# A change to a kernel

A Trainium2 kernel in Tile for eight cores. Each change is traced through the code before it is run; then its result is given, and at the end why.

## The inputs

From the reference program:

~~~python
kernel_name = 'mk_adj_resnorm_d2_adj_256_4a4ca0'
~~~

The reference program's inputs, by name, type and shape, before any split over the cores:

~~~text
x: bfloat16 [64, 256, 256]
adj: bfloat16 [64, 256, 256]
L0_gnn_W: bfloat16 [256, 256]
L0_gnn_b: bfloat16 [256]
L0_gnn_alpha: bfloat16 [1]
L1_gnn_w_se: bfloat16 [3, 256]
L1_gnn_b_se: bfloat16 [3]
L1_gnn_conv1_w: bfloat16 [256, 256, 1]
L1_gnn_bn1_g: bfloat16 [256]
L1_gnn_bn1_b: bfloat16 [256]
L1_gnn_bn1_m: bfloat16 [256]
L1_gnn_bn1_v: bfloat16 [256]
L1_gnn_conv2_w: bfloat16 [256, 256, 17]
L1_gnn_bn2_g: bfloat16 [256]
L1_gnn_bn2_b: bfloat16 [256]
L1_gnn_bn2_m: bfloat16 [256]
L1_gnn_bn2_v: bfloat16 [256]
L1_gnn_w_msg: bfloat16 [256, 256]
L1_gnn_b_msg: bfloat16 [256]
L1_gnn_w_ih: bfloat16 [768, 512]
L1_gnn_b_ih: bfloat16 [768]
L1_gnn_w_hh: bfloat16 [768, 256]
L1_gnn_b_hh: bfloat16 [768]
~~~

## The kernel

This version passes the check below.

~~~python
from concourse import mybir
import concourse.bass as bass
from concourse.libnrt import CoreAddress, get_dma_mask_from_physical, logical_to_physical_core_id
from concourse.masks import make_identity
BF = mybir.dt.bfloat16
F32 = mybir.dt.float32
ALU = mybir.AluOpType
ACT = mybir.ActivationFunctionType
AX = mybir.AxisListType
def input_shard_spec():
    ax = ("core_a", "core_b", "hbm")
    return {"x": (ax, None, None), "adj": (ax, None, None), "L1_gnn_conv2_w": (None, "hbm", None)}
def chip_cores(arm):
    first = arm.logical - arm.logical % 8
    return [logical_to_physical_core_id(first + r, arm.node_id_4, trn_type="TRN2") for r in range(8)]
def kernel(tc, ins, outs):
    nc = tc.nc
    V, S, G, T = nc.vector, nc.scalar, nc.gpsimd, nc.tensor
    out = outs[0]
    NB = 8
    from contextlib import ExitStack
    with ExitStack() as es:
        cp = es.enter_context(tc.tile_pool(name="const", bufs=1))
        bp = es.enter_context(tc.tile_pool(name="big", bufs=1))
        op = es.enter_context(tc.tile_pool(name="over", bufs=1))
        wp = es.enter_context(tc.tile_pool(name="wqp", bufs=1))
        sh = es.enter_context(tc.tile_pool(name="shared", bufs=1))
        wk = es.enter_context(tc.tile_pool(name="work", bufs=2))
        sp = es.enter_context(tc.tile_pool(name="small", bufs=3))
        ps = es.enter_context(tc.tile_pool(name="ps", bufs=4, space=bass.MemoryType.PSUM))
        pc = es.enter_context(tc.tile_pool(name="pc", bufs=2, space=bass.MemoryType.PSUM))
        pst = es.enter_context(tc.tile_pool(name="pst", bufs=2, space=bass.MemoryType.PSUM))
        def pbank(shape):
            return ps.tile(shape, F32, name="pb", tag="pb")
        def cbank(shape):
            return pc.tile(shape, F32, name="pc", tag="pc")
        def pbt(shape):
            return pst.tile(shape, BF, name="pt", tag="pt")
        pid = nc.sync.partition_id()
        x_sb = op.tile([128, 16, 256], BF, name="x_sb", offset=0)
        adj_sb = op.tile([128, 16, 256], BF, name="adj_sb", offset=8192)
        def load_pair(g):
            for eng, dst, src in ((nc.sync, adj_sb, ins["adj"]), (nc.scalar, x_sb, ins["x"])):
                eng.dma_start(
                    out=dst[:, 4 * g : 4 * g + 4, :].rearrange("p (b t) m -> p b (t m)", t=2),
                    in_=src[2 * g : 2 * g + 2].rearrange("b (p t) m -> p b (t m)", t=2),
                )
        load_pair(0)
        W_raw = sh.tile([128, 2, 256], BF, name="W_raw", offset=0)
        w1_raw = sh.tile([128, 2, 256], BF, name="w1_raw", offset=1024)
        wm_raw = sh.tile([128, 2, 256], BF, name="wm_raw", offset=2048)
        whh_raw = sh.tile([128, 6, 256], BF, name="whh_raw", offset=3072)
        wih_raw = sh.tile([128, 6, 512], BF, name="wih_raw", offset=6144)
        w2_raw = sh.tile([128, 2, 128 * 17], BF, name="w2_raw", offset=12288)
        al_b = cp.tile([128, 1], BF, name="al_b")
        nc.sync.dma_start(out=al_b[:], in_=ins["L0_gnn_alpha"][:].partition_broadcast(128))
        nc.sync.dma_start(out=W_raw[:], in_=ins["L0_gnn_W"].rearrange("(c p) f -> p c f", p=128))
        b_bc = cp.tile([128, 256], BF, name="b_bc")
        nc.scalar.dma_start(out=b_bc[:], in_=ins["L0_gnn_b"][:].partition_broadcast(128))
        v2row = cp.tile([4, 128], BF, name="v2row")
        for i, nm in enumerate(("bn2_g", "bn2_v")):
            nc.sync.dma_start(out=v2row[2 * i : 2 * i + 2, :], in_=ins["L1_gnn_" + nm].rearrange("(c p) -> c p", p=128))
        load_pair(1)
        nw = 127 * 17 + 5
        nc.sync.dma_start(
            out=w2_raw[:, :, 0:nw],
            in_=ins["L1_gnn_conv2_w"].rearrange("(c p) f k -> p c (f k)", p=128)[:, :, bass.ds((pid // 2) * 4, nw)],
        )
        load_pair(2)
        nc.sync.dma_start(out=wm_raw[:], in_=ins["L1_gnn_w_msg"].rearrange("(c p) f -> p c f", p=128))
        nc.sync.dma_start(out=w1_raw[:], in_=ins["L1_gnn_conv1_w"].rearrange("(c p) f o -> p c (f o)", p=128))
        ident = cp.tile([128, 128], BF, name="ident")
        make_identity(nc, ident[:])
        ones_r = cp.tile([1, 128], BF, name="ones_r")
        V.memset(ones_r[:], 1.0)
        ones_c = cp.tile([128, 1], BF, name="ones_c")
        V.memset(ones_c[:], 1.0)
        mhalf = cp.tile([128, 4], F32, name="mhalf")
        V.memset(mhalf[:], -0.5)
        vrow = cp.tile([32, 128], BF, name="vrow")
        V.memset(vrow[:], 0.0)
        nc.sync.dma_start(
            out=adj_sb[:, 12:16, :].rearrange("p (b t) m -> p b (t m)", t=2),
            in_=ins["adj"][6:8].rearrange("b (p t) m -> p b (t m)", t=2),
        )
        nc.sync.dma_start(
            out=x_sb[:, 12:16, :].rearrange("p (b t) m -> p b (t m)", t=2),
            in_=ins["x"][6:8].rearrange("b (p t) m -> p b (t m)", t=2),
        )
        vo = {}
        r0 = 0
        for nm, c in (
            ("bn1_g", 2),
            ("bn2_g", 2),
            ("bn1_b", 2),
            ("bn2_b", 2),
            ("bn1_m", 2),
            ("bn2_m", 2),
            ("bn1_v", 2),
            ("bn2_v", 2),
            ("b_ih", 6),
            ("b_hh", 6),
        ):
            nc.sync.dma_start(out=vrow[r0 : r0 + c, :], in_=ins["L1_gnn_" + nm].rearrange("(c p) -> c p", p=128))
            vo[nm] = r0
            r0 += c
        wse_raw = cp.tile([3, 256], BF, name="wse_raw")
        nc.sync.dma_start(out=wse_raw[:], in_=ins["L1_gnn_w_se"][:, :])
        bm_bc = cp.tile([128, 256], BF, name="bm_bc")
        nc.sync.dma_start(out=bm_bc[:], in_=ins["L1_gnn_b_msg"][:].partition_broadcast(128))
        bm_row = cp.tile([1, 259], BF, name="bm_row")
        nc.sync.dma_start(out=bm_row[:, 256:259], in_=ins["L1_gnn_b_se"][:].unsqueeze(0))
        nc.sync.dma_start(out=whh_raw[:], in_=ins["L1_gnn_w_hh"].rearrange("(c p) f -> p c f", p=128))
        nc.sync.dma_start(out=wih_raw[:], in_=ins["L1_gnn_w_ih"].rearrange("(c p) f -> p c f", p=128))
        al = cp.tile([128, 1], F32, name="al")
        V.tensor_scalar(al[:], al_b[:], 1e-10, None, ALU.max)
        adjT = bp.tile([128, NB, 2, 256], BF, name="adjT")
        x1T = bp.tile([128, 2, NB, 256], BF, name="x1T")
        hP = bp.tile([128, 2, 2, NB, 2, 68], BF, name="hP")
        msg = bp.tile([128, 16, 256], BF, name="msg")
        nmpT = op.tile([128, NB, 2, 256], BF, name="nmpT", offset=0)
        cvT = op.tile([128, NB, 2, 256], BF, name="cvT", offset=8192)
        hPz = hP[:].rearrange("p i e b t c -> p (i e b t) c")
        G.memset(hPz[:, :, 0:2], 0.0)
        G.memset(hPz[:, :, 66:68], 0.0)
        FL = [cp.tile([128, 2, 4, 32], BF, name="FL%d" % g) for g in range(2)]
        FR = [cp.tile([128, 2, 4, 32], BF, name="FR%d" % g) for g in range(2)]
        for g in range(2):
            G.memset(FL[g][:], 0.0)
            G.memset(FR[g][:], 0.0)
            G.memset(FL[g][:, :, :, 14:16], 1.0)
            G.memset(FR[g][:, :, :, 12:14], 1.0)
        def wtrans(raw, oc_n, ic_n, nm, eng):
            t = cp.tile([128, ic_n, oc_n * 128], BF, name=nm)
            step = 2 if oc_n == 2 else 1
            for i0 in range(0, ic_n, step):
                p = pbt([128, step, oc_n * 128])
                for i in range(step):
                    ic = i0 + i
                    for oc in range(oc_n):
                        T.transpose(p[:, i, oc * 128 : oc * 128 + 128], raw[:, oc, ic * 128 : ic * 128 + 128], ident[:])
                if eng is S:
                    S.copy(out=t[:, i0 : i0 + step, :], in_=p[:])
                else:
                    V.tensor_copy(out=t[:, i0 : i0 + step, :], in_=p[:])
            return t
        def wturn(raw, ic_n, nm, oc_n=6):
            t = cp.tile([128, ic_n, oc_n * 128], BF, name=nm)
            blocks = [(ic, oc) for ic in range(ic_n) for oc in range(oc_n)]
            tf = t[:].rearrange("p i f -> p (i f)")
            for k in range(0, len(blocks), 4):
                p = cbank([128, 512])
                for j, (ic, oc) in enumerate(blocks[k : k + 4]):
                    T.matmul(
                        p[:, j * 128 : j * 128 + 128],
                        lhsT=raw[:, oc, ic * 128 : ic * 128 + 128],
                        rhs=ident2[:],
                        start=True,
                        stop=True,
                    )
                S.copy(out=tf[:, k * 128 : k * 128 + 512], in_=p[:])
            return t
        s2 = cp.tile([128, 2], F32, name="s2")
        deg = cp.tile([128, 16], F32, name="deg")
        dinv = cp.tile([128, 16], F32, name="dinv")
        sqd = cp.tile([128, 16], F32, name="sqd")
        asq = cp.tile([128, 16], F32, name="asq")
        def col(t, j):
            return t[:, j : j + 1]
        st = {g: {} for g in range(4)}
        def l0_t(g):
            pt = pbt([128, 2, 2, 256])
            for b in range(2):
                for mc in range(2):
                    for c in range(2):
                        src = adj_sb[:, 4 * g + 2 * b + c, :].rearrange("p (m t) -> p t m", t=2)[:, mc]
                        T.transpose(pt[:, b, mc, c * 128 : c * 128 + 128], src, ident[:])
            st[g]["pt"] = pt
        def l0_e(g, eng):
            dst = adjT[:, 2 * g : 2 * g + 2]
            if eng is S:
                S.copy(out=dst, in_=st[g]["pt"][:])
            else:
                V.tensor_copy(out=dst, in_=st[g]["pt"][:])
        def l0_deg(g):
            d0 = cbank([128, 4])
            for j in range(4):
                b, c = divmod(j, 2)
                for mc in range(2):
                    T.matmul(
                        d0[:, j : j + 1],
                        lhsT=adjT[:, 2 * g + b, mc, c * 128 : c * 128 + 128],
                        rhs=ones_c[:],
                        start=mc == 0,
                        stop=mc == 1,
                    )
            st["d0", g] = d0
        def l0_inv(g):
            sl = slice(4 * g, 4 * g + 4)
            d0 = sp.tile([128, 4], F32, name="d0")
            V.tensor_copy(out=d0[:], in_=st["d0", g][:])
            V.scalar_tensor_tensor(deg[:, sl], d0[:], 0.0, d0[:], ALU.is_equal, ALU.add)
            G.tensor_tensor(dinv[:, sl], deg[:, sl], mhalf[:], ALU.pow)
            V.tensor_scalar(asq[:, sl], deg[:, sl], al[:], None, ALU.mult)
        def l0_ds(g):
            sl = slice(4 * g, 4 * g + 4)
            V.tensor_tensor(sqd[:, sl], deg[:, sl], dinv[:, sl], ALU.mult)
            dS = wk.tile([128, 4, 128], BF, name="dS")
            for j in range(4):
                if g < 2:
                    S.activation(dS[:, j, :], ident[:], ACT.Copy, scale=col(sqd, 4 * g + j))
                else:
                    G.tensor_scalar(dS[:, j, :], ident[:], col(sqd, 4 * g + j), None, ALU.mult)
            st[g]["dS"] = dS
        def l0_xs(g):
            for j in range(4 * g, 4 * g + 4):
                V.tensor_scalar(x_sb[:, j, :], x_sb[:, j, :], col(dinv, j), None, ALU.mult)
        def l0_a(g, js=range(4)):
            if js[0] == 0:
                st[g]["aD"] = wk.tile([128, 4, 128], BF, name="aD", bufs=3)
            aD = st[g]["aD"]
            for j in js:
                jj = 4 * g + j
                b, c = divmod(j, 2)
                V.scalar_tensor_tensor(
                    aD[:, j, :],
                    ident[:],
                    col(asq, jj),
                    adjT[:, 2 * g + b, c, c * 128 : c * 128 + 128],
                    ALU.mult,
                    ALU.add,
                )
        def l0_xb(g):
            sl = slice(4 * g, 4 * g + 4)
            xb = wk.tile([128, 4, 256], BF, name="xb")
            (G if g else V).tensor_tensor(xb[:], x_sb[:, sl, :], b_bc[:].unsqueeze(1).broadcast_to((128, 4, 256)), ALU.add)
            st[g]["xb"] = xb
        def l0_b(g, mid=None):
            s = st[g]
            hTs = []
            for b in range(2):
                if b and mid:
                    mid()
                p = pbank([128, 2, 256])
                for fc in range(2):
                    for nb in range(2):
                        for mc in range(2):
                            rhs = (
                                s["aD"][:, 2 * b + mc, :]
                                if mc == nb
                                else adjT[:, 2 * g + b, mc, nb * 128 : nb * 128 + 128]
                            )
                            T.matmul(
                                p[:, fc, nb * 128 : nb * 128 + 128],
                                lhsT=x_sb[:, 4 * g + 2 * b + mc, fc * 128 : fc * 128 + 128],
                                rhs=rhs,
                                start=mc == 0,
                                stop=mc == 1,
                            )
                hT = wk.tile([128, 2, 256], BF, name="hT%d" % b)
                S.copy(out=hT[:], in_=p[:])
                hTs.append(hT)
            s["hTs"] = hTs
        def l0_c(g):
            s = st[g]
            hTs = s["hTs"]
            mv = sp.tile([128, 4, 2], F32, name="mv")
            pys = []
            for b in range(2):
                p = pbank([128, 2, 256])
                for c in range(2):
                    for fc in range(2):
                        T.matmul(
                            p[:, c, :],
                            lhsT=hTs[b][:, fc, c * 128 : c * 128 + 128],
                            rhs=WT[:, fc, :],
                            start=fc == 0,
                            stop=False,
                        )
                    T.matmul(
                        p[:, c, :],
                        lhsT=s["dS"][:, 2 * b + c, :],
                        rhs=s["xb"][:, 2 * b + c, :],
                        start=False,
                        stop=True,
                    )
                for c in range(2):
                    bs = sp.tile([128, 6], F32, name="bs")
                    V.bn_stats(out=bs[:], in_=p[:, c, :])
                    V.bn_aggr(out=mv[:, 2 * b + c, :], in_=bs[:])
                pys.append(p)
            s["mv"], s["pys"] = mv, pys
        def l0_rstd(g):
            s = st[g]
            mv = s["mv"]
            rstd = sp.tile([128, 4], F32, name="rstd")
            V.scalar_tensor_tensor(rstd[:], deg[:, 4 * g : 4 * g + 4], 1e-5, mv[:, :, 1], ALU.mult, ALU.add)
            G.tensor_tensor(rstd[:], rstd[:], mhalf[:], ALU.pow)
            s["rstd"] = rstd
        def l0_x1(g):
            s = st[g]
            mv, pys, rstd = s["mv"], s["pys"], s["rstd"]
            nmr = sp.tile([128, 4], F32, name="nmr")
            V.scalar_tensor_tensor(nmr[:], mv[:, :, 0], -1.0, rstd[:], ALU.mult, ALU.mult)
            x1 = wk.tile([128, 4, 256], BF, name="x1")
            for j in range(4):
                S.activation(
                    x1[:, j, :], pys[j // 2][:, j % 2, :], ACT.Identity, bias=nmr[:, j : j + 1], scale=rstd[:, j : j + 1]
                )
            s["x1"] = x1
        def l0_ln(g):
            l0_rstd(g)
            l0_x1(g)
        def l0_d(g):
            x1 = st[g]["x1"]
            pt = pbt([128, 2, 2, 256])
            for dc in range(2):
                for j in range(4):
                    T.transpose(
                        pt[:, dc, j // 2, (j % 2) * 128 : (j % 2) * 128 + 128], x1[:, j, dc * 128 : dc * 128 + 128], ident[:]
                    )
            V.tensor_copy(out=x1T[:, :, 2 * g : 2 * g + 2, :], in_=pt[:])
        def msgs(g):
            for b in range(2 * g, 2 * g + 2):
                p = pbank([128, 2, 256])
                for c in range(2):
                    for dc in range(2):
                        T.matmul(
                            p[:, c, :],
                            lhsT=x1T[:, dc, b, c * 128 : c * 128 + 128],
                            rhs=wm2[:, dc, :],
                            start=dc == 0,
                            stop=dc == 1,
                        )
                m = wk.tile([128, 2, 256], BF, name="mb")
                V.tensor_tensor(m[:], p[:], bm_bc[:].unsqueeze(1).broadcast_to((128, 2, 256)), ALU.add)
                V.tensor_scalar(msg[:, 2 * b : 2 * b + 2, :], m[:], 0.0, None, ALU.max)
        def conv1(g):
            for oc in range(2):
                p = pbank([128, 4, 64, 2])
                for ic in range(2):
                    T.matmul(
                        p[:],
                        lhsT=w1T[:, ic, oc * 128 : oc * 128 + 128],
                        rhs=x1T[:, ic, 2 * g : 2 * g + 2, :],
                        start=ic == 0,
                        stop=ic == 1,
                    )
                S.activation(
                    hP[:, oc, :, 2 * g : 2 * g + 2, :, 2:66].rearrange("p e b t c -> p (b t) c e"),
                    p[:],
                    ACT.Relu,
                    bias=t1[:, oc : oc + 1],
                    scale=s1[:, oc : oc + 1],
                )
        def adj_s(q4):
            b0 = 4 * q4
            p = pbank([128, 2, 4, 3])
            for q in range(4):
                for c in range(2):
                    for dc in range(2):
                        T.matmul(
                            p[:, c, q, :],
                            lhsT=x1T[:, dc, b0 + q, c * 128 : c * 128 + 128],
                            rhs=wse2[:, dc, :],
                            start=dc == 0,
                            stop=False,
                        )
                    T.matmul(p[:, c, q, :], lhsT=ones_r[:], rhs=bm_row[:, 256:259], start=False, stop=True)
            st["s", q4] = p
        def adj_feat(q4):
            p = st["s", q4]
            L, R = FL[q4], FR[q4]
            s = sp.tile([128, 2, 4, 3], F32, name="s")
            sq = sp.tile([128, 2, 4, 3], F32, name="sq")
            nsq = sp.tile([128, 2, 4, 1], F32, name="nsq")
            V.tensor_copy(out=s[:], in_=p[:])
            V.tensor_copy(out=R[:, :, :, 0:3], in_=s[:])
            V.tensor_tensor(R[:, :, :, 3:6], s[:], R[:, :, :, 0:3], ALU.subtract)
            V.tensor_copy(out=R[:, :, :, 6:12], in_=R[:, :, :, 0:6])
            for i in range(2):
                V.tensor_scalar(L[:, :, :, 3 * i : 3 * i + 3], R[:, :, :, 0:3], 2.0, None, ALU.mult)
                V.tensor_scalar(L[:, :, :, 6 + 3 * i : 9 + 3 * i], R[:, :, :, 3:6], 2.0, None, ALU.mult)
            V.tensor_tensor(sq[:], s[:], s[:], ALU.mult)
            V.tensor_reduce(out=nsq[:], in_=sq[:], axis=AX.X, op=ALU.add, negate=True)
            V.tensor_copy(out=L[:, :, :, 12:13], in_=nsq[:])
            V.tensor_tensor(L[:, :, :, 13:14], nsq[:], L[:, :, :, 12:13], ALU.subtract)
            V.tensor_copy(out=R[:, :, :, 14:16], in_=L[:, :, :, 12:14])
        def adj_tr(q4):
            L, R = FL[q4], FR[q4]
            pt = pbt([128, 2, 2, 128])
            for i, F in enumerate((L, R)):
                for c in range(2):
                    T.transpose(pt[:, i, c, :], F[:, c, :, :].rearrange("p b f -> p (b f)"), ident[:])
            FT = wk.tile([128, 2, 2, 128], BF, name="FT")
            V.tensor_copy(out=FT[:], in_=pt[:])
            st["FT", q4] = FT
        def adj_g(q4, qs):
            FT = st["FT", q4]
            pg = {q: pbank([128, 2, 256]) for q in qs}
            for mc in range(2):
                for q in qs:
                    rs = slice(32 * q, 32 * q + 32)
                    T.matmul(
                        pg[q][:, mc, :],
                        lhsT=FT[rs, 0, mc, :],
                        rhs=FT[rs, 1, :, :],
                        start=True,
                        stop=True,
                        tile_position=(32 * q, 0),
                    )
            for q in qs:
                A = wk.tile([128, 2, 256], BF, name="A")
                S.activation(A[:], pg[q][:], ACT.Exp)
                V.tensor_tensor(A[:], A[:], adjT[:, 4 * q4 + q, :, :], ALU.mult)
                st["A", 4 * q4 + q] = A
        def adj_n(q4, qs):
            for q in qs:
                bb = 4 * q4 + q
                A = st["A", bb]
                p = pbank([128, 2, 256])
                for dc in range(2):
                    for mc in range(2):
                        T.matmul(
                            p[:, dc, :],
                            lhsT=msg[:, 2 * bb + mc, dc * 128 : dc * 128 + 128],
                            rhs=A[:, mc, :],
                            start=mc == 0,
                            stop=mc == 1,
                        )
                S.copy(out=nmpT[:, bb, :, :], in_=p[:])
        wq = wp.tile([128, 8, 10, 256], BF, name="wq", offset=0)
        T0, T1, T2, T3, S02, S13, S01, S23, SA, TX = range(10)
        wst = sh.tile([128, 10, 256], BF, name="wst", offset=21504)
        dg2 = cp.tile([128, 2, 128], BF, name="dg2")
        def bn2_scale():
            pt = pbt([128, 4])
            T.transpose(pt[:], v2row[:], ident[:4, :4])
            v2 = cp.tile([128, 4], F32, name="v2")
            V.tensor_copy(out=v2[:], in_=pt[:])
            V.tensor_scalar(v2[:, 2:4], v2[:, 2:4], 1e-5, None, ALU.add)
            G.tensor_tensor(s2[:], v2[:, 2:4], mhalf[:, 0:2], ALU.pow)
            st["v2"] = v2
        def bn2_diag():
            V.tensor_tensor(s2[:], s2[:], st["v2"][:, 0:2], ALU.mult)
            for c in range(2):
                V.tensor_scalar(dg2[:, c, :], ident[:], s2[:, c : c + 1], None, ALU.mult)
        def conv2_weights():
            for k0, n in ((0, 2), (2, 2), (4, 1)):
                p = cbank([128, n, 256])
                for k in range(n):
                    for oc in range(2):
                        k17 = w2_raw[:, oc, :].rearrange("p (f k) -> p f k", k=17)
                        T.matmul(
                            p[:, k, oc * 128 : oc * 128 + 128],
                            lhsT=k17[:, :, k0 + k],
                            rhs=dg2[:, oc, :],
                            start=True,
                            stop=True,
                        )
                d = k0 if k0 < 4 else TX
                if k0 == 2:
                    V.tensor_copy(out=wst[:, d : d + n, :], in_=p[:])
                else:
                    S.copy(out=wst[:, d : d + n, :], in_=p[:])
        def conv2_sums():
            V.tensor_tensor(wst[:, S02 : S13 + 1, :], wst[:, T0 : T1 + 1, :], wst[:, T2 : T3 + 1, :], ALU.add)
            ph = wst[:, T0 : T3 + 1, :].rearrange("p (a b) f -> p a b f", b=2)
            V.tensor_tensor(wst[:, S01 : S23 + 1, :], ph[:, :, 0, :], ph[:, :, 1, :], ALU.add)
            V.tensor_tensor(wst[:, SA, :], wst[:, S01, :], wst[:, S23, :], ALU.add)
        def taps(base, n5):
            return [(i, base) for i in range(4)] + ([(3, TX)] if n5 else [])
        def conv2(q4):
            b0 = 4 * q4
            def P(i, sh_=0, n=68):
                return hP[:, :, i // 2, b0 : b0 + 4, i % 2, sh_ : sh_ + n]
            def lt(nm, n):
                return wk.tile([128, 2, 4, 68], BF, name=nm, tag=nm, bufs=1)
            def sub(nm, a, b, n):
                t = lt(nm, n)
                V.tensor_tensor(t[:, :, :, 0:n], a, b, ALU.subtract)
                return t
            L22 = hP[:, :, 1, b0 : b0 + 4, 1, :]
            E1 = sub("E1", P(2), P(3), 68)
            F1 = sub("F1", P(0, 1, 67), P(3, 0, 67), 67)
            L21 = sub("L21", P(1), P(3), 68)
            L23 = sub("L23", P(1, 1, 67), P(3, 0, 67), 67)
            E0 = sub("E0", P(0), P(1), 68)
            F0 = sub("F0", P(2), P(1), 68)
            L11 = sub("L11", E0[:], E1[:], 68)
            L13 = sub("L13", E0[:, :, :, 1:68], E1[:, :, :, 0:67], 67)
            L31 = sub("L31", F0[:, :, :, 0:67], F1[:, :, :, 0:67], 67)
            L33 = sub("L33", F0[:, :, :, 1:68], F1[:, :, :, 0:67], 67)
            def leaf(p, src, tp, oc, stop=True):
                n = 2 * len(tp)
                i = 0
                for ic in range(2):
                    for t, w in enumerate(tp):
                        T.matmul(
                            p,
                            lhsT=wq[:, 2 * w[0] + ic, w[1], oc * 128 : oc * 128 + 128],
                            rhs=src[:, ic, :, t : t + 64],
                            start=i == 0,
                            stop=stop and i == n - 1,
                        )
                        i += 1
            for oc in range(2):
                pa = cbank([128, 4, 64])
                leaf(pa[:], L22, taps(SA, True), oc)
                m22 = wk.tile([128, 256], BF, name="m22")
                S.copy(out=m22[:], in_=pa[:].rearrange("p b c -> p (b c)"))
                pe = cbank([128, 2, 4, 64])
                leaf(pe[:, 0], E1, taps(S02, True), oc)
                leaf(pe[:, 1], F1, taps(S13, False), oc)
                ex = wk.tile([128, 2, 256], BF, name="ex")
                S.copy(out=ex[:], in_=pe[:].rearrange("p k b c -> p k (b c)"))
                pf = cbank([128, 2, 4, 64])
                leaf(pf[:, 0], L21, taps(S01, True), oc)
                leaf(pf[:, 1], L23, taps(S23, False), oc)
                e2 = wk.tile([128, 2, 256], BF, name="e2")
                S.copy(out=e2[:], in_=pf[:].rearrange("p k b c -> p k (b c)"))
                pq = wk.tile([128, 2, 256], BF, name="pq")
                V.tensor_tensor(pq[:], ex[:], m22[:].unsqueeze(1).broadcast_to((128, 2, 256)), ALU.add)
                rr = wk.tile([128, 2, 2, 256], BF, name="rr")
                for e in range(2):
                    V.tensor_tensor(
                        rr[:, e], pq[:], e2[:, e : e + 1, :].broadcast_to((128, 2, 256)), ALU.add
                    )
                    V.tensor_tensor(
                        rr[:, e].rearrange("p k (b c) -> p k b c", b=4),
                        rr[:, e].rearrange("p k (b c) -> p k b c", b=4),
                        x1T[:, oc, b0 : b0 + 4, :].rearrange("p b (k c e) -> p e k b c", e=2, k=2)[:, e],
                        ALU.add,
                    )
                for e in range(2):
                    po = cbank([128, 2, 4, 64])
                    for k in range(2):
                        src, base, n5 = (((L11, T0, True), (L31, T1, False)), ((L13, T2, False), (L33, T3, False)))[e][k]
                        tp = taps(base, n5)
                        leaf(po[:, k], src, tp, oc)
                    u = wk.tile([128, 2, 256], BF, name="u")
                    V.tensor_tensor(u[:], po[:].rearrange("p k b c -> p k (b c)"), rr[:, e], ALU.add)
                    S.activation(
                        cvT[:, b0 : b0 + 4, oc, :].rearrange("p b (k c e) -> p e k b c", e=2, k=2)[:, e],
                        u[:].rearrange("p k (b c) -> p k b c", b=4),
                        ACT.Relu,
                        bias=t2[:, oc : oc + 1],
                    )
        def gru(b0, nb, half=None):
            bs = slice(b0, b0 + nb)
            nt = 256 if half is None else 128
            tk = slice(0, 256) if half is None else slice(128 * half, 128 * half + 128)
            src_i = [cvT[:, bs, 0, tk], cvT[:, bs, 1, tk], nmpT[:, bs, 0, tk], nmpT[:, bs, 1, tk]]
            src_h = [x1T[:, 0, bs, tk], x1T[:, 1, bs, tk]]
            def gt(nm):
                return wk.tile([128, nb, nt], BF, name="%s%d" % (nm, b0), tag=nm, padded_shape=[128, 2, 256])
            yT = wk.tile([128, 2, nb, nt], BF, name="yT%d" % b0, tag="yT", padded_shape=[128, 2, 2, 256])
            for dc in range(2):
                def gate(gi, use_i, use_h, bank, stop=True):
                    p = bank([128, nb, nt])
                    o = gi * 256 + dc * 128
                    ops = []
                    if use_h:
                        ops += [(whhT[:, i, o : o + 128], src_h[i]) for i in range(2)]
                    if use_i:
                        ops += [(wihT[:, i, o : o + 128], src_i[i]) for i in (2, 3, 0, 1)]
                    for j, (l, r) in enumerate(ops):
                        T.matmul(p[:], lhsT=l, rhs=r, start=j == 0, stop=stop and j == len(ops) - 1)
                    return p
                pr = gate(0, True, True, pbank)
                r = gt("r")
                S.activation(r[:], pr[:], ACT.Sigmoid, bias=brz[:, dc : dc + 1])
                ph = gate(2, False, True, pbank)
                t = gt("t")
                V.scalar_tensor_tensor(t[:], ph[:], bhn[:, dc : dc + 1], r[:], ALU.add, ALU.mult)
                pn = gate(2, True, False, cbank, stop=half is None)
                pz = gate(1, True, True, pbank)
                z = gt("z")
                S.activation(z[:], pz[:], ACT.Sigmoid, bias=brz[:, 2 + dc : 3 + dc])
                w = gt("f")
                if b0 < 4:
                    S.activation(w[:], pz[:], ACT.Sigmoid, bias=nbrz[:, 2 + dc : 3 + dc], scale=-1.0)
                else:
                    V.tensor_scalar(w[:], z[:], -1.0, 1.0, ALU.mult, ALU.add)
                n = gt("n")
                if half is None:
                    V.tensor_tensor(t[:], pn[:], t[:], ALU.add)
                    S.activation(n[:], t[:], ACT.Tanh, bias=bin_[:, dc : dc + 1])
                else:
                    T.matmul(pn[:], lhsT=ident[:], rhs=t[:], start=False, stop=True)
                    S.activation(n[:], pn[:], ACT.Tanh, bias=bin_[:, dc : dc + 1])
                u = gt("d")
                V.tensor_scalar(u[:], z[:], 1.0, None, ALU.add)
                V.tensor_tensor(u[:], u[:], x1T[:, dc, bs, tk], ALU.mult)
                V.tensor_tensor(w[:], w[:], n[:], ALU.mult)
                V.tensor_tensor(yT[:, dc, :, :], u[:], w[:], ALU.add)
            return yT
        ov = out.rearrange("(r b) (p t) f -> b p r (t f)", r=8, t=2)
        def finish(cc, recv, every, b0, nb, yT, p2p=False, half=None):
            nj = 2 * nb if half is None else 1
            if p2p:
                j0 = half or 0
                ob = every[:, 0, j0 : j0 + nj, :]
            else:
                ob = wk.tile([128, nj, 256], BF, name="ob%d" % b0, tag="ob", padded_shape=[128, 4, 256])[:]
            pt = pst.tile([128, nj, 256], BF, name="pt", tag="pt", padded_shape=[128, 4, 256])
            mv = sp.tile([128, 4, 2], F32, name="mv2")
            for j in range(nj):
                for dc in range(2):
                    T.transpose(
                        pt[:, j, dc * 128 : dc * 128 + 128],
                        yT[:, dc, j // 2, (j % 2) * 128 : (j % 2) * 128 + 128],
                        ident[:],
                    )
            for j in range(nj):
                bs = sp.tile([128, 6], F32, name="bs2")
                V.bn_stats(out=bs[:], in_=pt[:, j, :])
                V.bn_aggr(out=mv[:, j, :], in_=bs[:])
            rstd = sp.tile([128, 4], F32, name="rstd2")
            V.tensor_scalar(rstd[:, 0:nj], mv[:, 0:nj, 1], 1e-5, None, ALU.add)
            G.tensor_tensor(rstd[:, 0:nj], rstd[:, 0:nj], mhalf[:, 0:nj], ALU.pow)
            if b0 < 6:
                nmr = sp.tile([128, 4], F32, name="nmr2")
                V.scalar_tensor_tensor(nmr[:, 0:nj], mv[:, 0:nj, 0], -1.0, rstd[:, 0:nj], ALU.mult, ALU.mult)
            for j in range(nj):
                if b0 < 6:
                    S.activation(ob[:, j, :], pt[:, j, :], ACT.Identity, bias=nmr[:, j : j + 1], scale=rstd[:, j : j + 1])
                else:
                    V.tensor_scalar(
                        ob[:, j, :], pt[:, j, :], mv[:, j, 0:1], rstd[:, j : j + 1], ALU.subtract, ALU.mult
                    )
            ev = (every[:] if half is None else every[:, :, half : half + 1, :]).rearrange("p r c f -> p r (c f)")
            obf = ob.rearrange("p c f -> p (c f)")
            if not p2p:
                inc = cc.remote_dma_broadcast_einops(ev, obf, remote_sem=recv, repeat="R p f -> S p R f")
                cc.wait_inc(recv, inc, acquire=[ev])
            else:
                for arm in tc.SwitchCoreId([mybir.EngineType.Pool]):
                    phys = chip_cores(arm)
                    masks = [get_dma_mask_from_physical(c, phys[0]) for c in phys]
                    me = arm.logical % 8
                    to = CoreAddress.from_physical(phys[0])
                    if me:
                        cc.remote_dma(
                            ev[:, me, :],
                            obf,
                            remote_sem=recv,
                            pid=to.pnc,
                            routing_id=to.rid,
                            dma_engine_mask=masks[me],
                        )
                    else:
                        if b0 == 4:
                            cc.wait_entry_barrier(synchronizes=[ev])
                        cc.wait_inc(recv, sum(bin(m).count("1") for m in masks[1:]), acquire=[ev])
            def store():
                if half is not None:
                    nc.sync.dma_start(out=ov[b0][:, :, half * 256 : half * 256 + 256], in_=every[:, :, half, :])
                    return
                for b in range(nb):
                    nc.sync.dma_start(
                        out=ov[b0 + b], in_=every[:, :, 2 * b : 2 * b + 2, :].rearrange("p r t f -> p r (t f)")
                    )
            if p2p:
                with tc.If(pid == 0):
                    store()
            else:
                store()
        wflat = wq[:].rearrange("p r t f -> p r (t f)")
        with tc.collective(replica_groups=[list(range(8))], shared_outs=[wflat], sems=1) as cc:
            with tc.manual_schedule(
                engines={
                    mybir.EngineType.PE,
                    mybir.EngineType.Activation,
                    mybir.EngineType.DVE,
                    mybir.EngineType.Pool,
                }
            ):
                l0_t(0)
                l0_e(0, V)
                l0_deg(0)
                l0_xb(0)
                l0_inv(0)
                l0_a(0)
                WT = wtrans(W_raw, 2, 2, "WT", S)
                l0_xs(0)
                l0_ds(0)
                l0_t(1)
                l0_e(1, V)
                l0_b(0, lambda: l0_deg(1))
                l0_xb(1)
                l0_inv(1)
                l0_a(1)
                bn2_scale()
                l0_xs(1)
                l0_ds(1)
                l0_xb(2)
                l0_c(0)
                l0_t(2)
                l0_e(2, S)
                l0_b(1)
                l0_deg(2)
                l0_rstd(0)
                bn2_diag()
                l0_inv(2)
                l0_a(2, (0, 1))
                conv2_weights()
                l0_x1(0)
                l0_a(2, (2, 3))
                l0_xs(2)
                l0_ds(2)
                l0_c(1)
                l0_rstd(1)
                l0_d(0)
                ident2 = cp.tile([128, 128], BF, name="ident2")
                V.tensor_copy(out=ident2[:], in_=ident[:])
                l0_b(2)
                conv2_sums()
                inc = cc.remote_dma_broadcast_einops(
                    wflat, wst[:].rearrange("p t f -> p (t f)"), remote_sem=cc.sems[0], repeat="R p f -> S p R f"
                )
                pt = pbt([128, 40])
                T.transpose(pt[:, 0:32], vrow[:], ident[:32, :32])
                for ic in range(2):
                    T.transpose(pt[:, 32 + 4 * ic : 35 + 4 * ic], wse_raw[:, ic * 128 : ic * 128 + 128], ident[:3, :3])
                cv = cp.tile([128, 40], F32, name="cv")
                for lo, hi in ((0, 32), (32, 35), (36, 39)):
                    V.tensor_copy(out=cv[:, lo:hi], in_=pt[:, lo:hi])
                s12 = cp.tile([128, 4], F32, name="s12")
                t12 = cp.tile([128, 4], F32, name="t12")
                V.tensor_scalar(s12[:], cv[:, vo["bn1_v"] : vo["bn1_v"] + 4], 1e-5, None, ALU.add)
                G.tensor_tensor(s12[:], s12[:], mhalf[:], ALU.pow)
                wm2 = wturn(wm_raw, 2, "wm2", 2)
                w1T = wturn(w1_raw, 2, "w1T", 2)
                l0_x1(1)
                V.tensor_tensor(s12[:], s12[:], cv[:, vo["bn1_g"] : vo["bn1_g"] + 4], ALU.mult)
                V.tensor_tensor(t12[:], s12[:], cv[:, vo["bn1_m"] : vo["bn1_m"] + 4], ALU.mult)
                V.tensor_tensor(t12[:], cv[:, vo["bn1_b"] : vo["bn1_b"] + 4], t12[:], ALU.subtract)
                s1, t1, t2 = s12[:, 0:2], t12[:, 0:2], t12[:, 2:4]
                brz = cp.tile([128, 4], F32, name="brz")
                V.tensor_tensor(brz[:], cv[:, vo["b_ih"] : vo["b_ih"] + 4], cv[:, vo["b_hh"] : vo["b_hh"] + 4], ALU.add)
                nbrz = cp.tile([128, 4], F32, name="nbrz")
                V.tensor_scalar(nbrz[:], brz[:], -1.0, None, ALU.mult)
                bin_ = cv[:, vo["b_ih"] + 4 : vo["b_ih"] + 6]
                bhn = cv[:, vo["b_hh"] + 4 : vo["b_hh"] + 6]
                wse2 = cp.tile([128, 2, 3], BF, name="wse2")
                V.tensor_copy(
                    out=wse2[:], in_=cv[:, 32:40].rearrange("p (i f) -> p i f", i=2)[:, :, 0:3]
                )
                l0_t(3)
                l0_e(3, S)
                l0_xb(3)
                conv1(0)
                l0_d(1)
                l0_c(2)
                l0_deg(3)
                l0_rstd(2)
                l0_inv(3)
                l0_a(3)
                l0_x1(2)
                l0_xs(3)
                l0_ds(3)
                l0_b(3)
                msgs(0)
                conv1(1)
                l0_d(2)
                l0_c(3)
                l0_rstd(3)
                msgs(1)
                l0_x1(3)
            cc.wait_inc(cc.sems[0], inc, acquire=[wflat])
        adj_s(0)
        adj_feat(0)
        msgs(2)
        adj_tr(0)
        conv1(2)
        l0_d(3)
        adj_g(0, (0, 1))
        adj_s(1)
        adj_feat(1)
        adj_n(0, (0, 1))
        msgs(3)
        adj_g(0, (2, 3))
        conv1(3)
        adj_n(0, (2, 3))
        adj_tr(1)
        for qs in ((0, 1), (2, 3)):
            adj_g(1, qs)
            adj_n(1, qs)
        whhT = wturn(whh_raw, 2, "whhT")
        wihT = wturn(wih_raw, 4, "wihT")
        ev = [sh.tile([128, 8, 4, 256], BF, name="every%d" % i, offset=16384 * i) for i in range(2)]
        evs = [e[:].rearrange("p r c f -> p r (c f)") for e in ev]
        with tc.collective(replica_groups=[list(range(8))], shared_outs=evs, sems=2) as cc:
            conv2(0)
            finish(cc, cc.sems[0], ev[0], 0, 2, gru(0, 2))
            finish(cc, cc.sems[1], ev[1], 2, 2, gru(2, 2))
        conv2(1)
        ev = [wp.tile([128, 8, 2, 256], BF, name="every%d" % (4 + i), offset=8192 * i) for i in range(4)]
        evs = [e[:].rearrange("p r c f -> p r (c f)") for e in ev]
        with tc.collective(replica_groups=[list(range(8))], shared_outs=evs, sems=5) as cc:
            parts = [(4, None), (5, None), (6, None), (7, 0), (7, 1)]
            ys = [gru(4, 1)]
            for i, (b, half) in enumerate(parts):
                if i + 1 < len(parts):
                    ys.append(gru(parts[i + 1][0], 1, parts[i + 1][1]))
                with tc.high_priority():
                    finish(cc, cc.sems[i], ev[b - 4], b, 1, ys[i], True, half)
~~~

## The check

Each version is built for the chip and then run in the instruction-level simulator with its race detector on. The run must end, and the outputs must be finite and agree with the reference within bounds. A version can fail by a data race, a semaphore race, a deadlock, NaN or inf, wrong values, a read of memory that it has not written, or a refusal by the build. The simulator fills memory that was never written with NaN and refuses most reads of bytes that still belong to an earlier tile. Tile gives a tile its slot at its first write; tiles of one tag take their slots in the order in which the code first writes them, while other ready work may be reordered; a deadlock over slots is found when the kernel is built. The race detector takes semaphore waits and drains, with what follows from them, as order. Queue order serves between TensorE's matmuls and transposes, except in the row-tile case below; on another engine it does not order a compute instruction's write after an earlier compute instruction's read, whatever the distance. It also counts as data races, when nothing orders them, two engines on one PSUM bank and 32-partition quadrant, reads included; two matmuls from different row tiles of one tiling mode into one bank and quadrant; and two Pool instructions in which different Q7 cores both read or both write the same 16 partitions, the cores being counted from each operand's start partition. A wait on an engine's compute instruction covers its earlier compute instructions. Most reads of SBUF or PSUM bytes last written under another tensor's name are refused, padding included.

## Change 1, to the kernel above

~~~diff
--- before.py
+++ after.py
@@ -207,7 +207,7 @@
             V.tensor_tensor(sqd[:, sl], deg[:, sl], dinv[:, sl], ALU.mult)
             dS = wk.tile([128, 4, 128], BF, name="dS")
             for j in range(4):
-                if g < 2:
+                if g < 3:
                     S.activation(dS[:, j, :], ident[:], ACT.Copy, scale=col(sqd, 4 * g + j))
                 else:
                     G.tensor_scalar(dS[:, j, :], ident[:], col(sqd, 4 * g + j), None, ALU.mult)
@@ -261,13 +261,13 @@
                 S.copy(out=hT[:], in_=p[:])
                 hTs.append(hT)
             s["hTs"] = hTs
-        def l0_c(g):
+        def l0_c(g, bank=pbank):
             s = st[g]
             hTs = s["hTs"]
             mv = sp.tile([128, 4, 2], F32, name="mv")
             pys = []
             for b in range(2):
-                p = pbank([128, 2, 256])
+                p = bank([128, 2, 256])
                 for c in range(2):
                     for fc in range(2):
                         T.matmul(
@@ -464,10 +464,10 @@
                 else:
                     S.copy(out=wst[:, d : d + n, :], in_=p[:])
         def conv2_sums():
-            V.tensor_tensor(wst[:, S02 : S13 + 1, :], wst[:, T0 : T1 + 1, :], wst[:, T2 : T3 + 1, :], ALU.add)
+            G.tensor_tensor(wst[:, S02 : S13 + 1, :], wst[:, T0 : T1 + 1, :], wst[:, T2 : T3 + 1, :], ALU.add)
             ph = wst[:, T0 : T3 + 1, :].rearrange("p (a b) f -> p a b f", b=2)
-            V.tensor_tensor(wst[:, S01 : S23 + 1, :], ph[:, :, 0, :], ph[:, :, 1, :], ALU.add)
-            V.tensor_tensor(wst[:, SA, :], wst[:, S01, :], wst[:, S23, :], ALU.add)
+            G.tensor_tensor(wst[:, S01 : S23 + 1, :], ph[:, :, 0, :], ph[:, :, 1, :], ALU.add)
+            G.tensor_tensor(wst[:, SA, :], wst[:, S01, :], wst[:, S23, :], ALU.add)
         def taps(base, n5):
             return [(i, base) for i in range(4)] + ([(3, TX)] if n5 else [])
         def conv2(q4):
@@ -705,20 +705,20 @@
                 l0_inv(2)
                 l0_a(2, (0, 1))
                 conv2_weights()
+                conv2_sums()
                 l0_x1(0)
                 l0_a(2, (2, 3))
                 l0_xs(2)
                 l0_ds(2)
                 l0_c(1)
+                inc = cc.remote_dma_broadcast_einops(
+                    wflat, wst[:].rearrange("p t f -> p (t f)"), remote_sem=cc.sems[0], repeat="R p f -> S p R f"
+                )
                 l0_rstd(1)
                 l0_d(0)
                 ident2 = cp.tile([128, 128], BF, name="ident2")
                 V.tensor_copy(out=ident2[:], in_=ident[:])
                 l0_b(2)
-                conv2_sums()
-                inc = cc.remote_dma_broadcast_einops(
-                    wflat, wst[:].rearrange("p t f -> p (t f)"), remote_sem=cc.sems[0], repeat="R p f -> S p R f"
-                )
                 pt = pbt([128, 40])
                 T.transpose(pt[:, 0:32], vrow[:], ident[:32, :32])
                 for ic in range(2):
@@ -730,9 +730,9 @@
                 t12 = cp.tile([128, 4], F32, name="t12")
                 V.tensor_scalar(s12[:], cv[:, vo["bn1_v"] : vo["bn1_v"] + 4], 1e-5, None, ALU.add)
                 G.tensor_tensor(s12[:], s12[:], mhalf[:], ALU.pow)
-                wm2 = wturn(wm_raw, 2, "wm2", 2)
                 w1T = wturn(w1_raw, 2, "w1T", 2)
                 l0_x1(1)
+                l0_c(2, cbank)
                 V.tensor_tensor(s12[:], s12[:], cv[:, vo["bn1_g"] : vo["bn1_g"] + 4], ALU.mult)
                 V.tensor_tensor(t12[:], s12[:], cv[:, vo["bn1_m"] : vo["bn1_m"] + 4], ALU.mult)
                 V.tensor_tensor(t12[:], cv[:, vo["bn1_b"] : vo["bn1_b"] + 4], t12[:], ALU.subtract)
@@ -747,23 +747,23 @@
                 V.tensor_copy(
                     out=wse2[:], in_=cv[:, 32:40].rearrange("p (i f) -> p i f", i=2)[:, :, 0:3]
                 )
+                l0_rstd(2)
                 l0_t(3)
                 l0_e(3, S)
                 l0_xb(3)
                 conv1(0)
                 l0_d(1)
-                l0_c(2)
                 l0_deg(3)
-                l0_rstd(2)
                 l0_inv(3)
+                l0_x1(2)
+                conv1(1)
+                wm2 = wturn(wm_raw, 2, "wm2", 2)
                 l0_a(3)
-                l0_x1(2)
                 l0_xs(3)
                 l0_ds(3)
                 l0_b(3)
+                l0_d(2)
                 msgs(0)
-                conv1(1)
-                l0_d(2)
                 l0_c(3)
                 l0_rstd(3)
                 msgs(1)
~~~

### Trace

**Step 1: the hunks.**
- `l0_ds`: `g < 3`, so group 2's four `dS` writes move from Pool to ScalarE. Tag `dS`, SBUF.
- `l0_c(g, bank=pbank)`: the two accumulator tiles now come from a bank function given by the caller.
- `conv2_sums`: three adds on `wst` move from VectorE to Pool.
- Schedule, first block: `conv2_sums()` goes directly after `conv2_weights()`, and the broadcast of `wst` goes after `l0_c(1)`. Touches `wst`, `wflat`, `cc.sems[0]`.
- Schedule, second block: `wm2 = wturn(...)` leaves its place before `w1T`; `l0_c(2, cbank)` comes after `l0_x1(1)`. Tag `pc`, two slots.
- Schedule, third block: `l0_rstd(2)` is earlier; `l0_deg(3)`, `l0_inv(3)`, `l0_x1(2)`, `conv1(1)`, `wm2`, `l0_a(3)` now follow each other in that order; `l0_d(2)` precedes `msgs(0)`.

**Step 2: are the new operands of `dS` legal and written?** `S.activation(dS[:, j, :], ident[:], ACT.Copy, scale=col(sqd, 4 * g + j))` reads columns 8 to 11 of `sqd` for g = 2. `V.tensor_tensor(sqd[:, sl], ...)` with `sl = 8:12` writes them on the line above. The form is the one used for g = 0 and 1, a [128,1] scale with SBUF operands. The `dS` slot of group 0 is freed by the matmuls of `l0_c(0)`, which precede `l0_ds(2)` in the code and need nothing from it. Closed.

**Step 3: can Pool do the `wst` adds, and in order?** All operands are bf16 in SBUF: `wst` comes from `sh`. Pool may not touch PSUM, and no operand is in PSUM. The inputs T0 to T3 (planes 0 to 3) are written by the copies of `conv2_weights` for `k0` = 0 and 2, both earlier in the code. The first add writes planes 4 and 5, the second planes 6 and 7, the third plane 8 from 6 and 7. TX, plane 9, is written by the `k0 = 4` copy. All ten planes exist before the broadcast.

The Trainium skill's GPSIMD page warns that consecutive Pool instructions are no barrier between different Q7 cores. Here every operand spans partitions 0 to 127 from partition 0, so of what Pool wrote each core reads only what it wrote itself. The third add, which reads planes 6 and 7, also gets a tracked dependency on the second. No race comes from this.

**Step 4: does the earlier broadcast read or write too soon?** It reads `wst[:]` after the adds and the three copies, by tile dependence. It writes `wflat`, the `wq` tile in pool `wp`, which nothing else uses until `conv2`. The increment `inc` is still consumed once, by `cc.wait_inc(cc.sems[0], inc, acquire=[wflat])` after the manual block. The moved call uses the same semaphore and shape, and no wait was removed. Nothing fails here on the printed lines.

**Step 5: names and reads after the moves.** `msgs(0)` needs `wm2`, which is assigned after `conv1(1)` and before `msgs(0)`. `wturn` needs `ident2`, copied earlier. `conv1(0)` needs `w1T`, `s1`, `t1`, all set before it. `conv1(1)` reads `x1T[:, ic, 2:4, :]`, written by `l0_d(1)`, which precedes it. `l0_d(2)` reads `x1` of group 2, written by `l0_x1(2)` earlier. `l0_c(2)` reads `WT`, `hTs`, `dS`, `xb` of group 2, all earlier. Every name has its writer.

**Step 6: do two `pc` slots suffice?** The pool is `tc.tile_pool(name="pc", bufs=2, space=bass.MemoryType.PSUM)` with the single tag `pc`. Its first writes around the change, in code order:
1. `l0_deg(2)`: one [128,4] tile, read by `l0_inv(2)`.
2. `conv2_weights`: three tiles, each read by a copy.
3. `w1T`: four blocks, so one tile, read by `S.copy`.
4. `l0_c(2, cbank)`, b = 0: tile P0.
5. `l0_c(2, cbank)`, b = 1: tile P1.
6. `l0_deg(3)`: tile D3.
7. `wm2`: one tile.

The tiles up to number 3 have their readers directly behind them and drain. P0 and P1 then hold both slots. Their readers are `V.bn_stats(out=bs[:], in_=p[:, c, :])` and, through `pys.append(p)`, the four `S.activation(x1[:, j, :], pys[j // 2][:, j % 2, :], ...)` of `l0_x1(2)`. P0 is therefore not released before j = 0 and 1 of `l0_x1(2)` have run, and P1 not before j = 2 and 3.

D3's first write is the matmul `d0[:, j : j + 1]` in `l0_deg(3)`, with `d0 = cbank([128, 4])`. It is written in the code before `l0_x1(2)`. It must wait for P0's release, hence for ScalarE's `l0_x1(2)`.

**Step 7: can `l0_x1(2)` run while `l0_deg(3)` waits?** Its activations need `nmr`, which VectorE writes: `V.scalar_tensor_tensor(nmr[:], mv[:, :, 0], -1.0, rstd[:], ...)`. The new code order is
`l0_deg(3)`, `l0_inv(3)`, `l0_x1(2)`.
On VectorE, `l0_inv(3)` puts `V.tensor_copy(out=d0[:], in_=st["d0", g][:])` in front of that `nmr` instruction. The copy reads D3, so it needs `l0_deg(3)` done.

The chain closes:
- VectorE's copy in `l0_inv(3)` waits for TensorE's `l0_deg(3)`.
- `l0_deg(3)` waits for the slot of P0.
- P0's slot waits for ScalarE's activations of `l0_x1(2)`.
- Those wait for `nmr` on VectorE.
- `nmr` stands behind the copy of `l0_inv(3)` on VectorE.

**Step 8: may the scheduler break it by moving `nmr` forward?** The calls sit inside `with tc.manual_schedule(engines={PE, Activation, DVE, Pool})`. The body of `manual_schedule` is not printed; its name, its list of engines and the hand-made interleaving (`l0_b(0, lambda: l0_deg(1))`, `l0_a(2, (0, 1))` split in two) indicate that code order is kept on those four engines. VectorE and TensorE are both listed. Under that reading nothing may pull `nmr` over the copy. Only if the scope left DVE free to reorder would the cycle open, since `nmr` itself depends only on `mv` and `rstd`.

Before the change, `l0_c(2)` took its two tiles from tag `pb`, so D3 found `pc` free after `w1T`. The cycle thus arises from the bank argument with `l0_deg(3)` still on `cbank`.

**Step 9: remaining slots, briefly.** In `pb`, the `l0_c(1)` tiles are freed by `l0_x1(1)`, ahead of `conv1(0)` and of `conv1(1)`; `l0_b(2)` frees its tiles by its own copies. Tag `x1` has two slots: group 2 reuses group 0's, read by `l0_d(0)` much earlier. `nmr`, `rstd` and `mv` have three each, and the older readers come first. In the manual block the `pt` tiles in `pst` are each read by a copy close behind. No second cycle appears.

**Step 10: weighing.** The Pool adds, the early broadcast and the moved weights close. The third tile of tag `pc` does not: with two slots both held by group 2's accumulators, `l0_deg(3)` and `l0_x1(2)` wait on each other through VectorE's order. This is met while slots are assigned, before any value could be wrong. The forecast is a deadlock over slots, found when the kernel is built.

Verdict before the run: it deadlocks (chance of passing: 5 in 100).

### Result

The version deadlocked.

~~~text
concourse.bass_interp.DeadlockException: Deadlock detected!
Tile pc_618 (needed by I-619, InstMatmult from kernel.py::190) is waiting for a slot of tag 'pc' (without tag= or offset=, a tile's tag is its name) of pool 'pc' (bufs=2); all of that tag's slots are held by pc_550, pc_563.
Tile every0_1078 (needed by I-1080, InstRemoteDMABroadcastHostgenTriggerAnt from kernel.py::794) is waiting for a slot of tag 'offset=0 bytes=16384 bufs=1 align_bytes=32' of pool 'shared' (bufs=1); live tiles on the bytes of that tag's free slots: whh_raw_133, wih_raw_134, wm_raw_132.
If the tiles on a line above must be live at the same time, raise bufs= for their tag or give some of them another tag.
If tiles on the same bytes must be live at the same time, give one of them other bytes, for example with offset= or a larger ring window.
Core 0, ins I-620, InstMatmult from kernel.py::190 deadlocked waiting for instruction I-619, InstMatmult from kernel.py::190 to start in instruction I-620
Core 0, ins I-621, InstMatmult from kernel.py::190 deadlocked waiting for instruction I-620, InstMatmult from kernel.py::190 to start in instruction I-621
Core 0, ins I-625, InstMatmult from kernel.py::190 deadlocked waiting for instruction I-624, InstMatmult from kernels/tile_own_4
~~~

## Trying a fix

Steps 6 to 8 found this: `pc_618`, first written by I-619, is D3 of `l0_deg(3)`; `pc_550` and `pc_563` are P0 and P1. `every0_1078` is a consequence. The repair must put `l0_x1(2)` before `l0_deg(3)`; this keeps `cbank` and every other move.

~~~diff
--- before.py
+++ after.py
@@ -754,7 +754,7 @@
                 conv1(0)
                 l0_d(1)
+                l0_x1(2)
                 l0_deg(3)
                 l0_inv(3)
-                l0_x1(2)
                 conv1(1)
                 wm2 = wturn(wm_raw, 2, "wm2", 2)
~~~

The `nmr` instruction now precedes the copy of D3 on VectorE, so ScalarE can release P0 and P1 before `l0_deg(3)` needs a slot. D3 and `wm2` then fit in the two `pc` slots. `l0_x1(2)` already has `mv`, `rstd` and a free `x1` slot. No tile or byte is added. The remaining risk is a fault in the moved Pool adds or broadcast that the deadlock hid, which looks small. Chance of passing: 88 in 100.

The patched version passed the check.

The run confirms that the order `l0_x1(2)`, `l0_deg(3)`, `l0_inv(3)` cures the deadlock in the check; the patched version was not run on a chip. The cause's "must put" is too strong: `d0` could also come from `pbank`, another place to mend. The Pool adds and the early broadcast were not tested alone.

## Why change 1 failed

The deciding rule: a tag has `bufs` slots, and a new tile that finds them all held waits until the last access to a holder is done. In a hand-ordered schedule the last access to at least one holder must therefore not stand, on its own engine or through what it needs, behind a use of the new tile. Before the change the same three calls stood in that order, but `l0_c(2)` drew on `pbank`, so `pc` was free.

On a chip. The build stops while the instructions are being ordered, so no program exists and nothing reaches a chip.

The trace in hindsight. The forecast was right. Steps 6 and 7 decided it, and they hold. Step 8 rested on the unprinted body of `manual_schedule`; the deadlock agrees with its reading that nothing pulls `nmr` ahead of the copy. The build that deadlocked did not test the Pool adds and the early broadcast of steps 3 and 4; the patched version keeps those edits and passes. The trace named no second fault, and none showed.

To carry over. When an accumulator moves to another PSUM tag in a hand-ordered schedule, list that tag's first writes up to the accumulator's last reader, and check whether any later tile of the tag that finds no free slot must be written or read before that reader can run.
